# A change to a kernel

A Trainium2 kernel in raw Bass. Each change is traced through the code before it is run; then its result is given, and at the end why.

## The inputs

From the reference program:

~~~python
kernel_name = 'mk_cond_resid_d4_seqx_r4_c012d0'
~~~

The reference program's inputs, by name, type and shape:

~~~text
x: float32 [64, 64, 512]
itok_B_0_15: int32 [64]
itok_B_0_6: int32 [64]
itok_Bx257_0_4111: int32 [64, 257]
itok_B_37_3939: int32 [64]
itok_B_0_7: int32 [64]
fside_8xS_0: float32 [8, 64]
L0_cond_W: float32 [16, 512, 512]
L0_cond_b: float32 [16, 512]
L1_cond_W: float32 [512, 512]
L1_cond_A: float32 [8, 16, 512]
L1_cond_Bm: float32 [8, 512, 16]
L1_cond_scalings: float32 [8]
L2_cond_Wq: float32 [512, 512]
L2_cond_Wk: float32 [256, 512]
L2_cond_Wv: float32 [256, 512]
L2_cond_Wo: float32 [512, 512]
L2_cond_q_norm_scale: float32 [64]
L2_cond_k_norm_scale: float32 [64]
L2_cond_k_blocks: float32 [4112, 4, 16, 64]
L2_cond_v_blocks: float32 [4112, 4, 16, 64]
L3_cond_weights: float32 [8, 64, 64]
~~~

## The kernel

This version passes the check below. Parts that the changes do not touch are left out, as marked.

~~~python
import concourse.bass as bass
from concourse import mybir
from contextlib import ExitStack
F32 = mybir.dt.float32
F32R = mybir.dt.float32r
I32 = mybir.dt.int32
ALU = mybir.AluOpType
ACT = mybir.ActivationFunctionType
AX = mybir.AxisListType
NB, T, D = 64, 64, 512
P = 128
DC = D // P
NP = NB // 2
NE, NA, RANK, NS = 16, 8, 16, 8
H, G, HD = 8, 4, 64
GP = G // 2
BLK, NSLOT, NBLK = 16, 257, 4112
WIN = 256
NK = WIN + T
# ... lines 20 to 24 left out
PREP_STEP = NP - 22
# ... lines 26 to 28 left out
NONE = 60000
BIG = float(2.0 ** 100)
NEGLEN = WIN + WSLOT * BLK
# ... lines 32 to 40 stand in the diff
CS0 = TAB0 + 2 * 2 * 4 * 32
def build(nc, a):
    ctx = ExitStack()
    with ctx:
        def sb(name, shape, dt=F32, scope=ctx):
            return scope.enter_context(nc.sbuf_tensor(name, shape, dt))
        def sem(name):
            return ctx.enter_context(nc.semaphore(name))
        new_rows = nc.dram_tensor("new_rows", (NB * T, KVD), F32).ap()
        x2_dram = nc.dram_tensor("x2_dram", (NP, P, D), F32).ap()
        q_dram = nc.dram_tensor("q_dram", (NB, P, GP * P), F32).ap()
        writer = nc.dram_tensor("writer", (NBLK, BLK), I32).ap()
# ... lines 53 to 66 stand in the diff
        kvl_row = sb("kvl_row", [P, NB], I32)
        ad_row = sb("ad_row", [P, NB], I32)
        fcols = sb("fcols", [P, 12])
# ... lines 70 to 85 left out
        rows = [sb(f"rows{i}", [P, ROWLEN]) for i in range(2)]
# ... lines 87 to 95 left out
        kv = ring[:, :].rearrange("p (s c n) -> p s c n", s=KV_SLOTS, c=3)
# ... lines 97 to 113 left out
        with ExitStack() as first:
            w1_hi, w1_lo = (sb(n, [P, DC, D], F32R, first) for n in ("w1_hi", "w1_lo"))
            wqkv_hi, wqkv_lo = (sb(n, [P, DC, D + KVD], F32R, first) for n in ("wqkv_hi", "wqkv_lo"))
            lora_a = sb("lora_a", [P, DC, P], F32, first)
            lora_b = sb("lora_b", [P, D], F32, first)
            x1t = sb("x1t", [P, DC, P], F32, first)
# ... lines 120 to 135 stand in the diff
        sbias = sb("sbias", [P, 2, 1])
        ps = [ctx.enter_context(nc.psum_tensor(f"ps{i}", [P, 512], F32)) for i in range(8)]
        ps_l0, ps_t2, ps_t3, ps_t1, ps_q, ps_kv, ps_la, ps_l1 = ps
        ps_s, ps_kt, ps_pt, ps_pt2, ps_o, ps_x = ps[0:2], ps[2], ps[3:5], ps[5], ps[6], ps[7]
        ld_ids, ld_small, ld_w1, ld_wqkv, ld_late, ld_wo = (sem(n) for n in (
            "ld_ids", "ld_small", "ld_w1", "ld_wqkv", "ld_late", "ld_wo"))
        cols_i, win_idx_ready, win_loaded = sem("cols_i"), sem("win_idx_ready"), sem("win_loaded")
        dv = sem("dv")
        pool_set, gains_ready = sem("pool_set"), sem("gains_ready")
        runs_stored, runs_loaded, none_stored = sem("runs_stored"), sem("runs_loaded"), sem("none_stored")
        merged_ready, writer_stored, table_loaded = sem("merged_ready"), sem("writer_stored"), sem("table_loaded")
        rows_ready, idx_t, idx_ready = sem("rows_ready"), sem("idx_t"), sem("idx_ready")
        ld_in = [sem(f"ld_in{i}") for i in range(2)]
        ld_w0 = [sem(f"ld_w0{i}") for i in range(4)]
        l0_done, t1_done, la_done, h_done = sem("l0_done"), sem("t1_done"), sem("la_done"), sem("h_done")
        t2_done, qkv_done, t3_done = sem("t2_done"), sem("qkv_done"), sem("t3_done")
        x1_ready, xam_ready, x2_ready = sem("x1_ready"), sem("xam_ready"), sem("x2_ready")
        ss_ready, ab_ready = sem("ss_ready"), sem("ab_ready")
        wo_hi_ready, wo_lo_ready, othi_ready = sem("wo_hi_ready"), sem("wo_lo_ready"), sem("othi_ready")
        w_hi_ready, w1_lo_ready, wqkv_lo_ready = sem("w_hi_ready"), sem("w1_lo_ready"), sem("wqkv_lo_ready")
        x1hi_ready, x1lo_ready, x2hi_ready, x2lo_ready = (sem(n) for n in ("x1hi_ready", "x1lo_ready", "x2hi_ready", "x2lo_ready"))
        x1t_ready, qt_ready, sqv_ready = sem("x1t_ready"), sem("qt_ready"), sem("sqv_ready")
        xb_ready, tab_ready, rms_a, rms_ready = sem("xb_ready"), sem("tab_ready"), sem("rms_a"), sem("rms_ready")
        rot_sum, rot_ready = sem("rot_sum"), sem("rot_ready")
        st_x2 = [sem(f"st_x2{i}") for i in range(2)]
        st_kv = [sem(f"st_kv{i}") for i in range(2)]
        st_q = [sem(f"st_q{i}") for i in range(2)]
        ld_q = [sem(f"ld_q{i}") for i in range(4)]
        ld_pair = [sem(f"ld_pair{i}") for i in range(2)]
        g_old = [sem(f"g_old{i}") for i in range(KV_SLOTS)]
# ... lines 166 to 173 stand in the diff
        SMALL_DMAS = 10
        IN_DMAS = 6
        PAIR_DMAS = 5
        def loop(eng, step, slots, first, end, last):
            for n in range(first):
                step(n, n // slots, n % slots)
            with eng.Fori(first // slots, last // slots) as j:
                for s in range(slots):
                    step(j * slots + s, j, s)
            for n in range(last, end):
                step(n, n // slots, n % slots)
        def on(n, lag, count):
            return not isinstance(n, int) or 0 <= n - lag < count
        def wait(eng, semaphore, value):
            if not isinstance(value, int) or value > 0:
                eng.wait_ge(semaphore, value)
        waits_passed = {"pool": sem("pool_waits_passed"), "dve": sem("dve_waits_passed")}
# ... lines 191 to 196 left out
        def _(sp):
# ... lines 198 to 232 left out
            def phase_one(k, j, s):
                if on(k, 0, NP):
                    load_in(k, j, s)
                if on(k, 3, NP):
                    t = (s + 1) % 2
                    sp.wait_ge(x2_ready, k - 2)
                    sp.dma_start(x2_dram[bass.ds(k - 3, 1)].rearrange("o p d -> (o p) d"), x2[:, t, :]).then_inc(st_x2[t], 16)
                if on(k, 4, NP):
                    sp.wait_ge(rot_ready, k - 3)
                    sp.wait_ge(sqv_ready, k - 3)
# ... lines 243 to 250 stand in the diff
            sp.dma_start(tok_dram, tok1[0:NB, :]).then_inc(runs_stored, 16)
            sp.dma_start(blk_dram, win_f[0:NB, 1, 0:RUNS]).then_inc(runs_stored, 16)
# ... lines 253 to 255 left out
            sp.dma_start(tok_row.rearrange("p r o -> p (r o)"), tok_dram.rearrange("b n -> (b n)").partition_broadcast(P)).then_inc(
                runs_loaded, 16)
            sp.dma_start(blk_row[:, :], blk_dram.rearrange("b n -> (b n)").partition_broadcast(P)).then_inc(runs_loaded, 16)
            with sp.Fori(2, NP // 2) as j:
                for s in range(2):
                    phase_one(j * 2 + s, j, s)
            sp.wait_ge(merged_ready, 1)
            sp.dma_start(wo_stage, a["wo"]).then_inc(ld_wo, 16)
            for k in range(NP, NP + 4):
                phase_one(k, k // 2, k % 2)
            for s in range(2):
# ... lines 267 to 272 stand in the diff
                             q_dram[bass.ds(b, 1)].rearrange("o p n -> (o p) n")).then_inc(ld_q[s], 16)
            for b in range(2):
                load_queries(b, b)
            def phase_two(b, j, s):
                if on(b, -2, NB):
                    load_queries(b + 2, (s + 2) % 4)
                if s % 2 == 0 and on(b, 6, NB):
                    k, t = (b // 2 if isinstance(b, int) else j * 2 + s // 2) - 3, 1 - s // 2
                    sp.wait_ge(x4_ready, k + 1)
                    sp.dma_start(a["out"][bass.ds(k, 1)].rearrange("o p d -> (o p) d"), x4[:, t, :]).then_inc(st_out[t], 16)
                if s % 2 == 0 and on(b, 2, NB):
                    k, t = (b // 2 if isinstance(b, int) else j * 2 + s // 2) - 1, 1 - s // 2
                    wait(sp, x4_ready, k - 1)
                    sp.dma_start(x2_in[:, t, :], x2_dram[bass.ds(k, 1)].rearrange("o p d -> (o p) d")).then_inc(ld_pair[t], 16)
# ... lines 287 to 299 left out
        def _(pool):
# ... lines 301 to 329 left out
            def phase_one(k, j, s):
                if on(k, 2, NP):
                    pool.wait_ge(ss_ready, k - 1)
                    nc.gpsimd.tensor_tensor(rms[:, s, :], ss[:, s, :], neg_half[:, :], ALU.pow).then_inc(rms_ready, 1)
                    pool.wait_ge(ab_ready, k - 1)
                    wait(pool, rot_ready, k - 2)
                    nc.gpsimd.tensor_tensor(rot[:, :, :], rot_a[:, :, :], rot_b[:, :, :], ALU.add).then_inc(rot_sum, 1)
                    pool.wait_ge(rot_sum, k - 1)
                    pool.wait_ge(rms_ready, k - 1)
                    wait(pool, t3_done, k - 3)
                    wait(pool, st_kv[s], 16 * (j - 1))
                    nc.gpsimd.tensor_tensor(q_rot[:, s, :].rearrange("p (g d) -> p g d", d=HD), rot[:, 0:8, :],
                                            rms[:, s, 0:8].unsqueeze(2).to_broadcast([P, 8, HD]), ALU.mult)
                    nc.gpsimd.tensor_tensor(kv_out[:, s, 0:256].rearrange("p (g d) -> p g d", d=HD), rot[:, 8:12, :],
                                            rms[:, s, 8:12].unsqueeze(2).to_broadcast([P, 4, HD]), ALU.mult).then_inc(rot_ready, 1)
                if on(k, -1, NP):
                    sum_x_bias(k + 1, j + s, 1 - s)
                if on(k, 0, NP):
                    wait(pool, ab_ready, k - 1)
                    nc.gpsimd.tensor_tensor(tab[:, s, :, :, :].rearrange("p w f n -> p w (f n)"),
                                            gains[:, :, :, :].rearrange("p w f n -> p w (f n)"),
                                            cs[:, s, :].unsqueeze(1).to_broadcast([P, 2, P]), ALU.mult).then_inc(tab_ready, 1)
                if isinstance(k, int) and k in SIDE:
# ... lines 353 to 366 stand in the diff
                    pool.wait_ge(pv_done, PV_INCS * (b - KV_SLOTS + 1))
# ... lines 368 to 373 stand in the diff
                                        in_offset=bass.IndirectOffsetOnAxis(ap=idx[0:OWN, b, 4:5], axis=0)).then_inc(g_new[s], 16)
                pool.wait_ge(g_old[s], 32 * (b // KV_SLOTS + 1))
                for c in range(2):
# ... lines 377 to 383 stand in the diff
            for b in range(NB):
                gather_new(b)
                if b + KV_AHEAD < NB:
                    gather_old(b + KV_AHEAD)
        @block.tensor
        def _(pe):
            def phase_one(k, j, s):
                r = 1 - s
                if on(k, 0, NP):
# ... lines 393 to 396 left out
                    for c in range(DC):
                        for h in range(2):
                            last = nc.tensor.matmul(ps_l0[T * h:T * h + T, :], xt[:, s, c, T * h:T * h + T],
                                                    w0[:, 2 * s + h, c * D:(c + 1) * D], start=(c == 0), stop=(c == DC - 1))
                    last.then_inc(l0_done, 1)
                if on(k, 1, NP):
                    pe.wait_ge(x2_ready, k)
                    wait(pe, x2lo_ready, k - 1)
                    for c in range(DC):
                        last = nc.tensor.transpose(ps_t2[:, c * P:(c + 1) * P], x2[:, r, c * P:(c + 1) * P], ident[:, :])
                    last.then_inc(t2_done, 1)
                if isinstance(k, int) and k == NP:
# ... lines 409 to 416 stand in the diff
                    wait(pe, qt_ready, k - 2)
                    for c in range(DC):
                        last = nc.tensor.transpose(ps_t3[:, c * P:(c + 1) * P], q_rot[:, s, c * P:(c + 1) * P], ident[:, :])
                    last.then_inc(t3_done, 1)
                if on(k, 0, NP):
# ... lines 422 to 425 left out
                    for c in range(DC):
                        last = nc.tensor.transpose(ps_t1[:, c * P:(c + 1) * P], x1[:, s, c * P:(c + 1) * P], ident[:, :])
                    last.then_inc(t1_done, 1)
                if on(k, 1, NP):
# ... lines 430 to 440 left out
                    for ps_out, n0 in ((ps_q, 0), (ps_kv, D)):
                        for c in range(DC):
                            nc.tensor.matmul(ps_out[:, :], x2t_lo[:, c, :], wqkv_hi[:, c, n0:n0 + D], start=False, stop=False)
                        for c in range(DC):
                            last = nc.tensor.matmul(ps_out[:, :], x2t_hi[:, c, :], wqkv_lo[:, c, n0:n0 + D], start=False, stop=(c == DC - 1))
                    last.then_inc(qkv_done, 1)
                if on(k, 0, NP):
                    pe.wait_ge(x1t_ready, k + 1)
                    wait(pe, xam_ready, k)
                    for c in range(DC):
                        last = nc.tensor.matmul(ps_la[:, 0:P], lora_a[:, c, :], x1t[:, c, :], start=(c == 0), stop=(c == DC - 1))
                    last.then_inc(la_done, 1)
# ... lines 453 to 463 left out
                    nc.tensor.matmul(ps_l1[:, :], xam[:, s, :], lora_b[:, :], start=False, stop=True).then_inc(h_done, 1)
            loop(pe, phase_one, 2, 4, NP + 2, NP)
            pe.wait_ge(idx_ready, 1)
            pe.wait_ge(x2_ready, NP)
# ... lines 468 to 482 stand in the diff
            def phase_two(b, j, s):
                r = (s - 1) % KV_SLOTS
# ... lines 485 to 487 left out
                def scores(g):
                    wait(pe, sm_ready, G * b + g - 1)
                    if g % 2 == 0:
# ... lines 491 to 522 stand in the diff
                        for n, (o_part, w_part) in enumerate(((ot_hi, wo_hi), (ot_hi, wo_lo), (ot_lo, wo_hi))):
                            last = nc.tensor.matmul(ps_x[:, :], o_part[:, pair_s, c, :], w_part[:, c, :],
                                                    start=(c == 0 and n == 0), stop=(c == DC - 1 and n == 2))
                    return last
                if on(b, 0, NB):
# ... lines 528 to 541 stand in the diff
                        pe.wait_ge(wo_hi_ready, 1)
                        pe.wait_ge(wo_lo_ready, 1)
                    wait(pe, x4_ready, pair)
                    project(range(DC // 2))
# ... lines 546 to 556 stand in the diff
                    nc.tensor.matmul(ps_x[:, :], bd[:, pair_s, :], x3[:, pair_s, :], start=True, stop=True).then_inc(l3_done, 1)
            loop(pe, phase_two, KV_SLOTS, KV_SLOTS, NB + 3, NB - KV_SLOTS)
        @block.scalar
        def _(act):
            act.wait_ge(ld_w1, 4 * 16)
            nc.scalar.activation(w1_hi[:, :, :], w1_stage, ACT.Copy).then_inc(w_hi_ready, 1)
            def phase_one(k, j, s):
                r = 1 - s
                if on(k, 1, NP):
                    act.wait_ge(t2_done, k)
                    wait(act, qkv_done, k - 1)
                    nc.scalar.activation(x2t_hi[:, :, :].rearrange("p c t -> p (c t)"), ps_t2[:, :], ACT.Copy).then_inc(x2hi_ready, 1)
                if on(k, 2, NP):
                    act.wait_ge(t3_done, k - 1)
                    wait(act, st_q[s], 16 * j - 16)
                    nc.scalar.activation(q_t[:, s, :, :, :], ps_t3[:, :].rearrange("p (c h t) -> p h c t", c=DC, h=2),
                                         ACT.Copy).then_inc(qt_ready, 1)
                if on(k, 0, NP):
                    act.wait_ge(t1_done, k + 1)
                    wait(act, h_done, k)
                    nc.scalar.activation(x1t_hi[:, :, :].rearrange("p c t -> p (c t)"), ps_t1[:, :], ACT.Copy).then_inc(x1hi_ready, 1)
                    nc.scalar.activation(x1t[:, :, :].rearrange("p c t -> p (c t)"), ps_t1[:, :], ACT.Copy).then_inc(x1t_ready, 1)
                if isinstance(k, int) and k == 0:
                    act.wait_ge(ld_wqkv, 3 * 16)
                    nc.scalar.activation(wqkv_hi[:, :, :], wqkv_stage, ACT.Copy).then_inc(w_hi_ready, 1)
                if on(k, 2, NP):
                    act.wait_ge(qt_ready, k - 1)
                    act.dma_start(q_dram[bass.ds(k * 2 - 4, 2)].rearrange("h p n -> p h n"),
                                  q_t[:, s, :, :, :].rearrange("p h c t -> p h (c t)")).then_inc(st_q[s], 16)
                if on(k, 1, NP):
                    act.wait_ge(qkv_done, k)
                    wait(act, ss_ready, k - 1)
                    nc.scalar.activation(sq[:, 0:8, :].rearrange("p g d -> p (g d)"), ps_q[:, :], ACT.Square)
                    nc.scalar.activation(sq[:, 8:12, :].rearrange("p g d -> p (g d)"), ps_kv[:, 0:256], ACT.Square)
                    wait(act, st_kv[r], 16 * (j - 1 + s))
                    nc.scalar.activation(kv_out[:, r, 256:512], ps_kv[:, 256:512], ACT.Copy).then_inc(sqv_ready, 1)
            loop(act, phase_one, 2, 4, NP + 2, NP)
# ... lines 594 to 600 stand in the diff
            nc.scalar.activation(wo_hi[:, :, :], wo_stage, ACT.Copy).then_inc(wo_hi_ready, 1)
            for p in range(GP):
                copy_keys(0, 0, p)
# ... lines 604 to 627 stand in the diff
                    copy_keys(b + 1, s + 1, 1)
# ... lines 629 to 635 stand in the diff
            loop(act, phase_two, 4, 4, NB + 1, NB - 4)
        @block.vector
        def _(dve):
            chain = [0]
            def link(ins):
                chain[0] += 1
# ... lines 642 to 648 stand in the diff
            link(V.tensor_scalar(icol[:, 3:4], icol[:, 2:3], 4, None, ALU.logical_shift_right))
            link(V.tensor_scalar(icol[:, 6:7], icol[:, 0:1], 4, None, ALU.logical_shift_right))
            link(V.tensor_tensor(icol[:, 4:5], icol[:, 3:4], fcols[:, BROW:BROW + 1], ALU.add))
            V.tensor_tensor(icol[:, 5:6], icol[:, 6:7], fcols[:, BROW:BROW + 1], ALU.add).then_inc(win_idx_ready, 1)
            link(V.tensor_scalar(scol[:, 1:2], icol[:, 0:1], float(WIN), None, ALU.is_ge))
            link(V.tensor_tensor(scol[:, 2:3], scol[:, 1:2], icol[:, 1:2], ALU.mult))
            link(V.scalar_tensor_tensor(icol[:, 7:8], icol[:, 0:1], float(WIN), scol[:, 2:3], ALU.min, ALU.add))
            for n in range(BITS):
                link(V.tensor_scalar(icol[:, 8:9], icol[:, 7:8], n, 1, ALU.logical_shift_right, ALU.bitwise_and))
                link(V.tensor_copy(bits[:, n:n + 1], icol[:, 8:9]))
            link(V.tensor_copy(scol[:, 3:4], icol[:, 1:2]))
            link(V.tensor_scalar(tmp1[:, :], mrow[:, :], scol[:, 3:4], None, ALU.subtract))
            link(V.tensor_scalar(tok1[:, :], tmp1[:, :], fcols[:, BCOL:BCOL + 1], None, ALU.add))
# ... lines 662 to 668 stand in the diff
                    link(V.tensor_scalar(gains[:, w, f, :], gain_in[:, w, 32 * half:32 * half + 32], g * sign, None, ALU.mult))
            V.tensor_copy(scol[:, 4:5], scol[:, 3:4]).then_inc(gains_ready, 1)
# ... lines 671 to 708 left out
            def shift_rows(part):
                for i in range(3 * part, 3 * part + 3):
                    n = BITS - 1 - i
                    size = NK + 2 ** n - 1
                    src, dst = rows[i % 2], rows[(i + 1) % 2]
# ... lines 714 to 727 stand in the diff
            for m in range(3):
                for part in range(MERGE_PARTS):
                    SIDE[PREP_STEP + MERGE_PARTS * m + part] = lambda m=m, part=part: merge_runs(m, part)
            def phase_one(k, j, s):
                r = 1 - s
                if on(k, 0, NP):
                    dve.wait_ge(l0_done, k + 1)
                    dve.wait_ge(xb_ready, k + 1)
                    wait(dve, t1_done, k - 1)
                    wait(dve, x2_ready, k - 1)
                    V.tensor_tensor(x1[:, s, :], ps_l0[:, :], xb[:, s, :], ALU.add).then_inc(x1_ready, 1)
                if on(k, 1, NP):
                    dve.wait_ge(x2hi_ready, k)
                    V.tensor_tensor(x2t_lo[:, :, :].rearrange("p c t -> p (c t)"), ps_t2[:, :],
                                    x2t_hi[:, :, :].rearrange("p c t -> p (c t)").bitcast(F32), ALU.subtract).then_inc(x2lo_ready, 1)
                if on(k, 0, NP):
                    dve.wait_ge(x1t_ready, k + 1)
                    V.tensor_tensor(x1t_lo[:, :, :], x1t[:, :, :], x1t_hi[:, :, :].bitcast(F32), ALU.subtract).then_inc(x1lo_ready, 1)
                if isinstance(k, int) and k in SIDE:
                    SIDE[k]()
                if on(k, 0, NP):
                    dve.wait_ge(la_done, k + 1)
                    wait(dve, h_done, k - 1)
                    V.tensor_tensor(xam[:, s, :].rearrange("p (h t) -> p h t", h=2), ps_la[:, 0:P].rearrange("p (h t) -> p h t", h=2),
                                    lora_mask[:, bass.ds(k * 2, 2)].unsqueeze(2).to_broadcast([P, 2, T]), ALU.mult).then_inc(xam_ready, 1)
                if on(k, 1, NP):
                    dve.wait_ge(sqv_ready, k)
                    wait(dve, rms_ready, k - 2)
                    V.tensor_reduce(ss[:, r, :], sq[:, :, :], AX.X, ALU.add).then_inc(rms_a, 1)
                    dve.wait_ge(rms_a, k)
                    V.tensor_scalar(ss[:, r, :], ss[:, r, :], 1.0 / HD, EPS, ALU.mult, ALU.add).then_inc(ss_ready, 1)
                    dve.wait_ge(tab_ready, k)
                    wait(dve, rot_sum, k - 1)
                    for w, src, g0, n in ((0, ps_q, 0, 8), (1, ps_kv, 8, 4)):
                        u = src[:, 0:n * HD].rearrange("p (g d) -> p g d", d=HD)
                        t = tab[:, r, w, :, :]
                        V.tensor_tensor(rot_a[:, g0:g0 + n, :], u, t[:, 0:2, :].rearrange("p f n -> p (f n)").unsqueeze(1).to_broadcast(
                            [P, n, HD]), ALU.mult)
                        V.tensor_tensor(rot_b[:, g0:g0 + n, 0:32], u[:, :, 32:64], t[:, 2, :].unsqueeze(1).to_broadcast([P, n, 32]), ALU.mult)
                        last = V.tensor_tensor(rot_b[:, g0:g0 + n, 32:64], u[:, :, 0:32], t[:, 3, :].unsqueeze(1).to_broadcast([P, n, 32]),
                                               ALU.mult)
                    last.then_inc(ab_ready, 1)
                if on(k, 0, NP):
                    dve.wait_ge(h_done, k + 1)
                    wait(dve, t2_done, k - 1)
                    wait(dve, st_x2[s], 16 * j)
                    V.tensor_tensor(x2[:, s, :], ps_l1[:, :], x1[:, s, :], ALU.add).then_inc(x2_ready, 1)
# ... lines 775 to 791 stand in the diff
                    V.tensor_tensor(ot_lo[:, t, :, T * h:T * h + T], ps_o[:, 0:2 * P].rearrange("p (c t) -> p c t", c=2 * GP),
                                    ot_hi[:, t, :, T * h:T * h + T].bitcast(F32), ALU.subtract).then_inc(ot_ready, 1)
                turn = s % 2 == 0 and on(b, 4, NB)
                pair, pair_s = (b // 2 if isinstance(b, int) else j * 2 + s // 2) - 2, s // 2
# ... lines 796 to 821 stand in the diff
                    dve.wait_ge(ld_pair[pair_s], PAIR_DMAS * 16 * j)
                    V.tensor_tensor(x3[:, pair_s, :], ps_x[:, :], x2_in[:, pair_s, :], ALU.add).then_inc(x3_ready, 1)
# ... lines 824 to 827 left out
                if turn:
# ... lines 829 to 831 left out
                    V.scalar_tensor_tensor(x4[:, pair_s, :], ps_x[:, :], sbias[:, pair_s, 0:1], x3[:, pair_s, :],
                                           ALU.add, ALU.add).then_inc(x4_ready, 1)
            loop(dve, phase_two, 4, 8, NB + 3, NB - 4)
def kernel(x, itok_B_0_15, itok_B_0_6, itok_Bx257_0_4111, itok_B_37_3939, itok_B_0_7, fside_8xS_0, L0_cond_W, L0_cond_b,
# ... lines 836 to 840 left out
    A = np.ascontiguousarray
# ... lines 842 to 850 left out
    arrays = {
# ... lines 852 to 867 left out
        "wv": A(np.asarray(L2_cond_Wv).reshape(G * HD, DC, P).transpose(2, 1, 0)),
        "wo": A(wo.reshape(P, DC, D)),
        "kvrows": A(kvrows),
        "w3": A(np.asarray(L3_cond_weights)),
        "b3": A(np.asarray(fside_8xS_0)[:, :, None]),
# ... lines 873 to 883 stand in the diff
    angle = np.arange(NSLOT * BLK, dtype=np.float32)[:, None] * inv.astype(np.float32)
    cos, sin = np.cos(angle).astype(np.float32), np.sin(angle).astype(np.float32)
    arrays.update({
        "fcols": fcols,
# ... lines 888 to 895 stand in the diff
    aps = {n: nc.dram_tensor("in_" + n, v.shape, mybir.dt.from_np(v.dtype), kind="ExternalInput").ap() for n, v in arrays.items()}
    aps["out"] = nc.dram_tensor("out", (NP, P, D), F32, kind="ExternalOutput").ap()
    build(nc, aps)
    r = run_bass_kernel_spmd(nc, [{"in_" + n: v for n, v in arrays.items()}], core_ids=[0])
    return r.results[0]["out"].reshape(NB, T, D)
~~~

## The check

Each version is built for the chip and then run in the instruction-level simulator with its race detector on. The run must end, and the outputs must be finite and agree with the reference within bounds. A version can fail by a data race, a semaphore race, a deadlock, NaN or inf, wrong values, a read of memory that it has not written, or a refusal by the build. The simulator fills memory that was never written with NaN and refuses most reads of bytes that still belong to an earlier tile.

## Change 1, to the kernel above

~~~diff
--- before.py
+++ after.py
@@ -32,9 +32,10 @@
 BITS = 9
 ROWLEN = NK + 2 ** BITS
 KV_SLOTS = 8
-KV_AHEAD = 2
-PV_INCS = 2
-OWN = T
+KV_AHEAD = 4
+KV_EARLY = 2
+PV_INCS = 1
+OWN = P
 XT0 = 4 * DC * D
 ROT0 = XT0 + 2 * DC * P
 TAB0 = ROT0 + 3 * 12 * HD
@@ -53,14 +54,13 @@
         tok_dram = nc.dram_tensor("tok_dram", (NB, RUNS * BLK), F32).ap()
         blk_dram = nc.dram_tensor("blk_dram", (NB, RUNS), F32).ap()
         ident = sb("ident", [P, P])
-        band = sb("band", [P, NK])
-        neg_iota = sb("neg_iota", [P, NK])
+        iota = sb("iota", [P, WIN])
         gains = sb("gains", [P, 2, 4, 32])
         gain_in = sb("gain_in", [P, 2, HD])
         ids_sb = sb("ids_sb", [1, 3, NB], I32)
         lora_mask = sb("lora_mask", [P, NB])
         neg_half = sb("neg_half", [P, 12])
-        thr = sb("thr", [P, NB])
+        first_key = sb("first_key", [P, NB])
         idx = sb("idx", [P, NB, 5], I32)
         scol = sb("scol", [P, 24])
         icol = sb("icol", [P, 16], I32)
@@ -120,16 +120,16 @@
             x1t_hi, x1t_lo, x2t_hi, x2t_lo = (sb(n, [P, DC, P], F32R, first) for n in ("x1t_hi", "x1t_lo", "x2t_hi", "x2t_lo"))
         q_in = sb("q_in", [P, 4, GP, P])
         wo_hi, wo_lo = (sb(n, [P, DC, D], F32R) for n in ("wo_hi", "wo_lo"))
-        kt = sb("kt", [P, 2, GP, NK])
+        kt = sb("kt", [P, 2, GP, T + NK])
         big = sb("big", [P, 2 * 2 * G * NK])
         sm = big[:, 0:2 * G * NK].rearrange("p (s g n) -> p s g n", s=2, g=G)
-        prob = big[:, 2 * G * NK:].rearrange("p (s g n) -> p s g n", s=2, g=G)
-        mask = sb("mask", [P, 2, NK])
+        prob = big[:, 2 * G * NK:].rearrange("p (s n) -> p s n", s=2)
+        mask = sb("mask", [P, 2, T + NK])
         neg_max = sb("neg_max", [P, 2, G])
         row_sum = sb("row_sum", [P, 2, G])
         recip = sb("recip", [P, 2, G])
         pt = sb("pt", [P, 2, 2, 2, P])
-        pt2 = sb("pt2", [T, 2, 2, P])
+        pt2 = sb("pt2", [P, 2, P])
         ot_hi, ot_lo = (sb(n, [P, 2, DC, P], F32R) for n in ("ot_hi", "ot_lo"))
         x2_in, x3, x4 = x_in, bias_in, x1
         bd = sb("bd", [P, 2, P])
@@ -166,8 +166,9 @@
         g_new = [sem(f"g_new{i}") for i in range(KV_SLOTS)]
         s_done, kt_done, pt_done, pv_done = sem("s_done"), sem("kt_done"), sem("pt_done"), sem("pv_done")
         wo_done, l3_done = sem("wo_done"), sem("l3_done")
+        ld_mask = sem("ld_mask")
         mask_ready, sm_ready, recip_ready = sem("mask_ready"), sem("sm_ready"), sem("recip_ready")
-        pt_ready, pt2_ready, ot_ready = sem("pt_ready"), sem("pt2_ready"), sem("ot_ready")
+        pt0_ready, pt1_ready, pt2_ready, ot_ready = sem("pt0_ready"), sem("pt1_ready"), sem("pt2_ready"), sem("ot_ready")
         x3_ready, x4_ready = sem("x3_ready"), sem("x4_ready")
         e_ready, kt_ready, prob_ready = sem("e_ready"), sem("kt_ready"), sem("prob_ready")
         st_out = [sem(f"st_out{i}") for i in range(2)]
@@ -243,8 +244,7 @@
                     sp.dma_start(new_rows[bass.ds((k - 4) * P, P), :], kv_out[:, s, :]).then_inc(st_kv[s], 16)
             for k in range(2, 4):
                 phase_one(k, k // 2, k % 2)
-            sp.dma_start(band[:, :], a["band"]).then_inc(ld_late, 16)
-            sp.dma_start(neg_iota[:, :], a["negiota"]).then_inc(ld_late, 16)
+            sp.dma_start(iota[:, :], a["iota"].partition_broadcast(P)).then_inc(ld_late, 16)
             sp.wait_ge(pool_set, 1)
             sp.dma_start(writer.rearrange("n o -> (n o)").rearrange("(p m) -> p m", p=P), none_i[:, :]).then_inc(none_stored, 16)
             sp.wait_ge(cols_i, 1)
@@ -267,6 +267,9 @@
                 sp.wait_ge(st_q[s], NP // 2 * 16)
                 sp.wait_ge(st_x2[s], NP // 2 * 16)
             sp.wait_ge(pool_set, 3)
+            for s in range(2):
+                sp.dma_start(mask[:, s, 0:T], a["own"]).then_inc(ld_mask, 16)
+                sp.dma_start(mask[:, s, NK:], a["own"]).then_inc(ld_mask, 16)
             def load_queries(b, s):
                 wait(sp, s_done, b * G - 3 * G if not isinstance(b, int) or b >= 4 else 0)
                 sp.dma_start(q_in[:, s, :, :].rearrange("p g m -> p (g m)"),
@@ -353,14 +356,6 @@
                     SIDE[k]()
             sum_x_bias(0, 0, 0)
             pool.wait_ge(gains_ready, 1)
-            loop(pool, phase_one, 2, 4, NP + 2, PREP_STEP)
-            pool.wait_ge(idx_ready, 1)
-            pool.wait_ge(l0_done, NP)
-            pool.wait_ge(h_done, NP)
-            pool.wait_ge(qkv_done, NP)
-            nc.gpsimd.memset(bd[:, :, :], 0.0).then_inc(pool_set, 1)
-            pool.wait_ge(rot_ready, NP)
-            pool.wait_ge(tab_ready, NP)
             def gather_old(b):
                 s = b % KV_SLOTS
                 if b >= KV_SLOTS:
@@ -368,6 +363,17 @@
                 for c in range(2):
                     pool.indirect_dma_start(out=kv[:, s, c, :], out_offset=None, in_=a["kvrows"],
                                             in_offset=bass.IndirectOffsetOnAxis(ap=idx[:, b, c:c + 1], axis=0)).then_inc(g_old[s], 16)
+            loop(pool, phase_one, 2, 4, NP + 1, PREP_STEP)
+            pool.wait_ge(idx_ready, 1)
+            pool.wait_ge(l0_done, NP)
+            for b in range(KV_EARLY):
+                gather_old(b)
+            phase_one(NP + 1, (NP + 1) // 2, (NP + 1) % 2)
+            pool.wait_ge(h_done, NP)
+            pool.wait_ge(qkv_done, NP)
+            nc.gpsimd.memset(bd[:, :, :], 0.0).then_inc(pool_set, 1)
+            pool.wait_ge(rot_ready, NP)
+            pool.wait_ge(tab_ready, NP)
             def gather_new(b):
                 s = b % KV_SLOTS
                 pool.indirect_dma_start(out=kv[0:OWN, s, 2, :], out_offset=None, in_=new_rows,
@@ -377,7 +383,7 @@
                     pool.indirect_dma_start(out=kv[:, s, c, :], out_offset=None, in_=new_rows,
                                             in_offset=bass.IndirectOffsetOnAxis(ap=idx[:, b, 2 + c:3 + c], axis=0),
                                             bounds_check=NB * T - 1, oob_is_err=False).then_inc(g_new[s], 16)
-            for b in range(KV_AHEAD):
+            for b in range(KV_EARLY, KV_AHEAD):
                 gather_old(b)
             for s in range(2):
                 pool.wait_ge(st_kv[s], NP // 2 * 16)
@@ -409,8 +415,7 @@
                     pe.wait_ge(rows_ready, 1)
                     pe.wait_ge(x1hi_ready, NP)
                     for c in range(3):
-                        n = P if c < 2 else T
-                        last = nc.tensor.transpose(ps_t1[0:n, c * P:(c + 1) * P], rows[1][:, c * P:c * P + n], ident[:, :])
+                        last = nc.tensor.transpose(ps_t1[:, c * P:(c + 1) * P], rows[1][:, c * P:(c + 1) * P], ident[:, :])
                     last.then_inc(idx_t, 1)
                 if on(k, 2, NP):
                     pe.wait_ge(rot_ready, k - 1)
@@ -468,15 +473,15 @@
             pe.wait_ge(ab_ready, NP)
             pe.wait_ge(sqv_ready, NP)
             pe.wait_ge(qt_ready, NP)
-            pe.wait_ge(ld_late, 2 * 16)
+            own_kt = ps_kt[:, 0:T + NK].rearrange("p (n t) -> p n t", t=T)[:, 0::5, :]
             def transpose_keys(b, j, s, p):
                 if p == 0:
                     pe.wait_ge(g_old[s], 32 * (j + 1))
                     pe.wait_ge(g_new[s], 48 * (j + 1))
                 wait(pe, kt_ready, 2 * b + p)
-                for c in range(3):
-                    n = P if c < 2 else T
-                    last = nc.tensor.transpose(ps_kt[:, c * P:c * P + n], kv[0:n, s, c, p * P:(p + 1) * P], ident[0:n, 0:n])
+                for c in range(2):
+                    nc.tensor.transpose(ps_kt[:, T + c * P:T + (c + 1) * P], kv[:, s, c, p * P:(p + 1) * P], ident[:, :])
+                last = nc.tensor.transpose(own_kt, kv[:, s, 2, p * P:(p + 1) * P], ident[:, :])
                 last.then_inc(kt_done, 1)
             for p in range(GP):
                 transpose_keys(0, 0, 0, p)
@@ -491,32 +496,38 @@
                         pe.wait_ge(kt_ready, 2 * b + g // 2 + 1)
                     if g == 0:
                         pe.wait_ge(ld_q[s % 4], 16 * (j * 2 + s // 4 + 1))
-                    r0 = HD * (g % 2)
-                    nc.tensor.matmul(ps_s[g % 2][:, 0:NK], q_in[r0:r0 + HD, s % 4, g // 2, :], kt[r0:r0 + HD, s % 2, g // 2, :],
+                    r0, k0 = HD * (g % 2), T * (1 - g % 2)
+                    nc.tensor.matmul(ps_s[g % 2][:, 0:NK], q_in[r0:r0 + HD, s % 4, g // 2, :], kt[r0:r0 + HD, s % 2, g // 2, k0:k0 + NK],
                                      start=True, stop=True).then_inc(s_done, 1)
-                def transpose_probs(p):
-                    pe.wait_ge(prob_ready, G * b - G + 2 * p + 2)
-                    wait(pe, pt_ready, 2 * b - 3 + p)
-                    wait(pe, pt2_ready, 2 * b - 2 + p)
-                    for q in range(2):
-                        for c in range(3):
-                            n = P if c < 2 else T
-                            dst = ps_pt[p][:, (q * 2 + c) * P:(q * 2 + c + 1) * P] if c < 2 else \
-                                ps_pt2[0:T, (p * 2 + q) * P:(p * 2 + q + 1) * P]
-                            last = nc.tensor.transpose(dst, prob[:, r % 2, 2 * p + q, c * P:c * P + n], ident[:, :])
+                def transpose_probs():
+                    for p, copied in ((0, pt0_ready), (1, pt1_ready)):
+                        pe.wait_ge(prob_ready, G * b - G + 2 * p + 2)
+                        wait(pe, copied, b - 1)
+                        for q in range(2):
+                            for c in range(2):
+                                last = nc.tensor.transpose(ps_pt[p][:, (q * 2 + c) * P:(q * 2 + c + 1) * P],
+                                                           prob[:, r % 2, (5 * p + 3 * q + c) * P:(5 * p + 3 * q + c + 1) * P], ident[:, :])
+                        last.then_inc(pt_done, 1)
+                    wait(pe, pt2_ready, b - 1)
+                    for p in range(GP):
+                        last = nc.tensor.transpose(ps_pt2[:, p * P:(p + 1) * P], prob[:, r % 2, (5 * p + 2) * P:(5 * p + 3) * P], ident[:, :])
                     last.then_inc(pt_done, 1)
-                def values(p):
-                    pe.wait_ge(pt_ready, 2 * b - 1 + p)
-                    pe.wait_ge(pt2_ready, 2 * b - 1 + p)
-                    if p == 0:
-                        wait(pe, ot_ready, b - 1)
-                    for c in range(3):
-                        n = P if c < 2 else T
+                def values():
+                    pe.wait_ge(pt0_ready, b)
+                    pe.wait_ge(pt1_ready, b)
+                    pe.wait_ge(pt2_ready, b)
+                    wait(pe, ot_ready, b - 1)
+                    for p in range(GP):
+                        for c in range(2):
+                            for q in range(2):
+                                v0 = G * HD + (2 * p + q) * HD
+                                nc.tensor.matmul(ps_o[HD * q:HD * q + HD, p * P:(p + 1) * P], kv[:, r, c, v0:v0 + HD], pt[:, p, q, c, :],
+                                                 start=(c == 0 and p == 0), stop=False, skip_group_check=True)
+                    for p in range(GP):
                         for q in range(2):
-                            rhs = pt[:, p, q, c, :] if c < 2 else pt2[:, p, q, :]
                             v0 = G * HD + (2 * p + q) * HD
-                            last = nc.tensor.matmul(ps_o[HD * q:HD * q + HD, p * P:(p + 1) * P], kv[0:n, r, c, v0:v0 + HD], rhs,
-                                                    start=(c == 0), stop=(c == 2))
+                            last = nc.tensor.matmul(ps_o[HD * q:HD * q + HD, p * P:(p + 1) * P], kv[T * q:T * q + T, r, 2, v0:v0 + HD],
+                                                    pt2[T * q:T * q + T, p, :], start=False, stop=(p == GP - 1), skip_group_check=True)
                     last.then_inc(pv_done, 1)
                 def project(chunks):
                     for c in chunks:
@@ -528,14 +539,12 @@
                     scores(0)
                     scores(1)
                 if on(b, 1, NB):
-                    transpose_probs(0)
+                    transpose_probs()
                 if on(b, 0, NB):
                     scores(2)
                     scores(3)
                 if on(b, -1, NB):
                     transpose_keys(b + 1, j + (s == KV_SLOTS - 1), (s + 1) % KV_SLOTS, 0)
-                if on(b, 1, NB):
-                    transpose_probs(1)
                 if first_half:
                     pe.wait_ge(ot_ready, 2 * pair + 2)
                     if isinstance(b, int) and b == 3:
@@ -546,11 +555,9 @@
                 if second_half:
                     project(range(DC // 2, DC)).then_inc(wo_done, 1)
                 if on(b, 1, NB):
-                    values(0)
+                    values()
                 if on(b, -1, NB):
                     transpose_keys(b + 1, j + (s == KV_SLOTS - 1), (s + 1) % KV_SLOTS, 1)
-                if on(b, 1, NB):
-                    values(1)
                 if second_half:
                     pe.wait_ge(x3_ready, pair + 1)
                     pe.wait_ge(ld_pair[pair_s], PAIR_DMAS * 16 * (j * 2 + s // 4))
@@ -594,7 +601,7 @@
             def copy_keys(b, s, p):
                 act.wait_ge(kt_done, 2 * b + p + 1)
                 wait(act, s_done, G * b - G if not isinstance(b, int) or b >= 2 else 0)
-                nc.scalar.activation(kt[:, s % 2, p, :], ps_kt[:, 0:NK], ACT.Copy).then_inc(kt_ready, 1)
+                nc.scalar.activation(kt[:, s % 2, p, :], ps_kt[:, 0:T + NK], ACT.Copy).then_inc(kt_ready, 1)
             act.wait_ge(ld_wo, 16)
             act.wait_ge(h_done, NP)
             act.wait_ge(qkv_done, NP)
@@ -604,24 +611,24 @@
             def phase_two(b, j, s):
                 def exps(g):
                     act.wait_ge(sm_ready, G * b + g + 1)
-                    wait(act, pt_done, 2 * b - 2)
-                    nc.scalar.activation(prob[:, s % 2, g, :], sm[:, s % 2, g, :], ACT.Exp, bias=neg_max[:, s % 2, g:g + 1],
+                    wait(act, pt_done, 3 * b - 3)
+                    nc.scalar.activation(prob[:, s % 2, g * NK:(g + 1) * NK], sm[:, s % 2, g, :], ACT.Exp, bias=neg_max[:, s % 2, g:g + 1],
                                          scale=-1.0, accum_out=row_sum[:, s % 2, g:g + 1]).then_inc(e_ready, 1)
-                def copy_own(p):
-                    act.wait_ge(pt_done, 2 * b - 1 + p)
-                    wait(act, pv_done, 2 * b - 3 + p)
-                    nc.scalar.activation(pt2[:, p, :, :].rearrange("p q t -> p (q t)"),
-                                         ps_pt2[0:T, p * 2 * P:(p + 1) * 2 * P], ACT.Copy).then_inc(pt2_ready, 1)
+                def copy_second():
+                    act.wait_ge(pt_done, 3 * b - 1)
+                    wait(act, pv_done, b - 1)
+                    nc.scalar.activation(pt[:, 1, :, :, :].rearrange("p q c t -> p (q c t)"), ps_pt[1][:, :], ACT.Copy).then_inc(pt1_ready, 1)
+                def copy_own():
+                    act.wait_ge(pt_done, 3 * b)
+                    nc.scalar.activation(pt2[:, :, :].rearrange("p q t -> p (q t)"), ps_pt2[:, 0:GP * P], ACT.Copy).then_inc(pt2_ready, 1)
                 if on(b, 0, NB):
                     exps(0)
                     exps(1)
                 if on(b, 1, NB):
-                    copy_own(0)
+                    copy_second()
+                    copy_own()
                 if on(b, 0, NB):
                     exps(2)
-                if on(b, 1, NB):
-                    copy_own(1)
-                if on(b, 0, NB):
                     exps(3)
                 if on(b, -1, NB):
                     copy_keys(b + 1, s + 1, 0)
@@ -629,7 +636,7 @@
                 if on(b, 1, NB):
                     pair = (b - 1) // 2 if isinstance(b, int) else j * 2 + (s - 1) // 2
                     h = (s - 1) % 2
-                    act.wait_ge(pv_done, 2 * b)
+                    act.wait_ge(pv_done, b)
                     wait(act, wo_done, pair - 1)
                     nc.scalar.activation(ot_hi[:, ((s - 1) % 4) // 2, :, T * h:T * h + T],
                                          ps_o[:, 0:2 * P].rearrange("p (c t) -> p c t", c=2 * GP), ACT.Copy).then_inc(othi_ready, 1)
@@ -642,7 +649,7 @@
                 ins.then_inc(dv, 1)
                 dve.wait_ge(dv, chain[0])
             V = nc.vector
-            BCOL, ACOL, BROW, R0 = 0, 1, 2, 3
+            BCOL, ACOL, BROW, R0, TCOL = 0, 1, 2, 3, 6
             dve.wait_ge(ld_small, SMALL_DMAS * 16)
             link(V.tensor_scalar(icol[:, 1:2], icol[:, 0:1], BLK - 1, None, ALU.bitwise_and))
             link(V.tensor_scalar(icol[:, 2:3], icol[:, 0:1], float(WIN), 0.0, ALU.subtract, ALU.max))
@@ -662,7 +669,8 @@
             link(V.scalar_tensor_tensor(tok1[:, :], tmp1[:, :], 0.0, tok1[:, :], ALU.is_ge, ALU.mult))
             link(V.scalar_tensor_tensor(tok1[:, :], tmp1[:, :], float(T - 1), tok1[:, :], ALU.is_le, ALU.mult))
             link(V.tensor_scalar(lora_mask[:, :], ad_row[:, :], fcols[:, ACOL:ACOL + 1], scol[:, 0:1], ALU.is_equal, ALU.mult))
-            link(V.tensor_scalar(thr[:, :], kvl_row[:, :], -BIG, BIG * WIN, ALU.mult, ALU.add))
+            link(V.tensor_scalar(first_key[:, :], kvl_row[:, :], -1.0, float(WIN), ALU.mult, ALU.add))
+            link(V.tensor_scalar(first_key[:, :], first_key[:, :], fcols[:, TCOL:TCOL + 1], None, ALU.max))
             link(V.tensor_scalar(gain_in[:, :, :], gain_in[:, :, :], 1.0, None, ALU.add))
             for w, g in ((0, -1.0 / 16.0), (1, 1.0)):
                 for f, half, sign in ((0, 0, 1.0), (1, 1, 1.0), (2, 1, -1.0), (3, 0, 1.0)):
@@ -714,14 +722,14 @@
                     link(V.tensor_tensor(shifted[:, 0:size], src[:, 2 ** n:2 ** n + size], src[:, 0:size], ALU.subtract))
                     link(V.scalar_tensor_tensor(dst[:, 0:size], shifted[:, 0:size], bits[:, n:n + 1], src[:, 0:size], ALU.mult, ALU.add))
                 if part == 2:
+                    link(V.tensor_copy(rows[1][:, NK:NK + T], rows[1][:, WIN:NK]))
                     V.tensor_copy(scol[:, 7:8], scol[:, 3:4]).then_inc(rows_ready, 1)
             def take_indices():
                 dve.wait_ge(idx_t, 1)
                 tview = ps_t1[:, :].rearrange("p (c w b) -> p c w b", c=4, w=2)
                 for c, w, col in ((0, 0, 0), (1, 0, 1), (0, 1, 2), (1, 1, 3)):
                     V.tensor_copy(idx[:, :, col], tview[:, c, w, :])
-                V.memset(idx[T:P, :, 4], 0)
-                V.tensor_copy(idx[0:T, :, 4], tview[0:T, 2, 1, :]).then_inc(idx_ready, 1)
+                V.tensor_copy(idx[:, :, 4], tview[:, 2, 1, :]).then_inc(idx_ready, 1)
             SIDE = {2: take_tables, ROW_STEP: make_rows, NP: take_indices}
             for part in range(3):
                 SIDE[ROW_STEP + 1 + part] = lambda part=part: shift_rows(part)
@@ -775,17 +783,18 @@
             loop(dve, phase_one, 2, 4, NP + 2, PREP_STEP)
             def make_mask(b, s):
                 wait(dve, sm_ready, G * b - G)
-                V.scalar_tensor_tensor(mask[:, s % 2, :], neg_iota[:, :], thr[:, bass.ds(b, 1)], band[:, :],
-                                       ALU.add, ALU.max).then_inc(mask_ready, 1)
-            dve.wait_ge(ld_late, 2 * 16)
+                V.tensor_scalar(mask[:, s % 2, T:NK], iota[:, :], first_key[:, bass.ds(b, 1)], BIG,
+                                ALU.is_lt, ALU.mult).then_inc(mask_ready, 1)
+            dve.wait_ge(ld_late, 16)
+            dve.wait_ge(ld_mask, 4 * 16)
             make_mask(0, 0)
             dve.wait_ge(wo_hi_ready, 1)
             V.tensor_tensor(wo_lo[:, :, :], wo_stage, wo_hi[:, :, :].bitcast(F32), ALU.subtract).then_inc(wo_lo_ready, 1)
             def phase_two(b, j, s):
-                def copy_probs(p):
-                    dve.wait_ge(pt_done, 2 * b - 1 + p)
-                    wait(dve, pv_done, 2 * b - 3 + p)
-                    V.tensor_copy(pt[:, p, :, :, :].rearrange("p q c t -> p (q c t)"), ps_pt[p][:, :]).then_inc(pt_ready, 1)
+                def copy_first():
+                    dve.wait_ge(pt_done, 3 * b - 2)
+                    wait(dve, pv_done, b - 1)
+                    V.tensor_copy(pt[:, 0, :, :, :].rearrange("p q c t -> p (q c t)"), ps_pt[0][:, :]).then_inc(pt0_ready, 1)
                 def split_outputs():
                     dve.wait_ge(othi_ready, b)
                     h, t = (s - 1) % 2, ((s - 1) % 4) // 2
@@ -796,26 +805,25 @@
                 def masked(g):
                     dve.wait_ge(s_done, G * b + g + 1)
                     wait_alone(dve, "dve", e_ready, G * b + g - 2 * G + 1)
-                    V.tensor_tensor_reduce(sm[:, s % 2, g, :], ps_s[g % 2][:, 0:NK], mask[:, s % 2, :], 1.0, 3.0e38,
+                    k0 = T * (1 - g % 2)
+                    V.tensor_tensor_reduce(sm[:, s % 2, g, :], ps_s[g % 2][:, 0:NK], mask[:, s % 2, k0:k0 + NK], 1.0, 3.0e38,
                                            ALU.add, ALU.min, accum_out=neg_max[:, s % 2, g:g + 1]).then_inc(sm_ready, 1)
                 if on(b, 0, NB):
                     dve.wait_ge(mask_ready, b + 1)
                     masked(0)
                     masked(1)
                 if on(b, 1, NB):
-                    copy_probs(0)
+                    copy_first()
                 if on(b, 0, NB):
                     masked(2)
                     masked(3)
-                if on(b, 1, NB):
-                    copy_probs(1)
                 if on(b, 0, NB):
                     dve.wait_ge(e_ready, G * b + G)
                     wait(dve, prob_ready, G * b - G)
                     V.reciprocal(recip[:, s % 2, :], row_sum[:, s % 2, :]).then_inc(recip_ready, 1)
                     dve.wait_ge(recip_ready, b + 1)
                     for g in range(G):
-                        V.tensor_scalar(prob[:, s % 2, g, :], prob[:, s % 2, g, :], recip[:, s % 2, g:g + 1], None,
+                        V.tensor_scalar(prob[:, s % 2, g * NK:(g + 1) * NK], prob[:, s % 2, g * NK:(g + 1) * NK], recip[:, s % 2, g:g + 1], None,
                                         ALU.mult).then_inc(prob_ready, 1)
                 if turn:
                     dve.wait_ge(wo_done, pair + 1)
@@ -873,11 +881,12 @@
     }
     row = np.arange(P)
     b, half = row % NB, row // NB
-    i, t = np.arange(NK)[None, :], (row % T)[:, None]
+    i, t = np.arange(T)[None, :], (row % T)[:, None]
     fcols = np.zeros((P, 12), np.float32)
     fcols[:, 0] = T * b + 1
     fcols[:, 1] = row // RANK
     fcols[:, 2] = b * NWIN
+    fcols[:, 6] = row % T + 1
     for m in range(3):
         fcols[:, 3 + m] = RUNS * b + 2 * m + half
     inv = np.float32(1.0) / np.float32(10000.0) ** (np.arange(HD // 2, dtype=np.float32) / np.float32(HD // 2))
@@ -888,8 +897,8 @@
         "mrow": A(np.broadcast_to(np.arange(RUNS * BLK, dtype=np.float32), (P, RUNS * BLK))),
         "runrow": A(np.broadcast_to(np.arange(NRUN, dtype=np.float32), (P, NRUN))),
         "ident": np.eye(P, dtype=np.float32),
-        "band": np.where((i > t) & (i <= WIN + t), 0.0, BIG).astype(np.float32),
-        "negiota": A(np.broadcast_to(-BIG * i, (P, NK)).astype(np.float32)),
+        "own": np.where(i <= t, 0.0, BIG).astype(np.float32),
+        "iota": np.arange(WIN, dtype=np.float32),
         "rope": A(np.concatenate([cos, cos, sin, sin], axis=1)),
     })
     nc = bacc.Bacc("TRN2", target_bir_lowering=False, num_devices=1)
~~~

### Trace

1. The hunks in order.
 - Constants: `KV_AHEAD` 4, `KV_EARLY` 2, `PV_INCS` 1, `OWN = P`.
 - Buffers: `iota`, `first_key` replace `band`, `neg_iota`, `thr`; `kt` and `mask` become 384 wide; `prob` becomes flat [P,2,1280]; `pt2` becomes [P,2,128].
 - Semaphores: `ld_mask`, `pt0_ready`, `pt1_ready`.
 - SP: one `ld_late` load, four `ld_mask` loads.
 - Pool: `gather_old` for 0 and 1 before `phase_one(NP + 1)`, 2 and 3 after.
 - PE: full index transposes; `own_kt`; scores offset by k0; three `pt_done` per block; one `pv_done` per block.
 - ACT and DVE: new copies and counts, the mask, duplicated index row, `idx[:, :, 4]` on all partitions.
 - Host: `fcols[:, 6]`, `own`, `iota`.

2. Space. Persistent bytes per partition change by -1280 - 1280 + 1024 = -1536. After the first scope: `kt` +1024, `mask` +512, `pt2` -1024, so +512. The sum falls by 1024 bytes when the second set is the larger, and falls otherwise too.

3. Is the key order consistent? `kt` holds own 0:64, window 64:320, own 320:384. For g even k0 = 64: window, then own. For g odd k0 = 0: own, then window. `mask` uses the same k0. Row g of `prob` starts at 320g. For p = 0, q = 0 window blocks are 0 and 1 (columns 0:256); block 2 (256:384) is own of g=0 and own of g=1; q = 1 window starts at 320+64 = 384, block 3. For p = 1 everything shifts by 640 = 5 blocks. The indices `5 * p + 3 * q + c` and `5 * p + 2` match.

4. Who writes the second own copy? `tensor_copy(rows[1][:, NK:NK + T], rows[1][:, WIN:NK])` follows the i = 8 shift, where dst is rows[1] and size is 320; `link` orders both sides. ROWLEN is 832, so 384 fits. The transpose c = 2 reads 256:384, all written. `tview[:, 2, 1, :]` takes input rows 64:128 and fills idx column 4 on 128 partitions; partition 64+t repeats partition t. The own gather then writes kv[0:128, s, 2], so rows 64:128 are defined.

5. `own_kt`: 384 columns as six groups of 64, step 5, gives groups 0 and 5, columns 0:64 and 320:384. The 128 transposed rows split as rows 0:64 and 64:128. With the two window transposes at 64:320, all 384 columns are written before ACT reads them. The output is fp32 in one bank, strided only between runs of 64.

6. Mask arithmetic. The old form kept i > t, i <= 256 + t and i >= 256 - kvl. The new window masks i < max(256 - kvl, t + 1), where column 6 is row % 64 + 1. Own keeps i <= t. `is_lt` then `mult` by 2^100 yields 0 or BIG. These agree.

7. Do the mask loads land on live memory? `mask` reuses memory of the first scope. SP issues them after `pool_set` 3, which Pool raises after `h_done` NP and `qkv_done` NP, and those are the last PE readers of the first-scope weights. DVE waits `ld_mask` 64 = 4 × 16 before the first mask. SP's wait depends on no phase-two work of DVE, so no cycle. `ld_late` now has one DMA and DVE waits 16.

8. Early gathers. Slots 0 and 1 are ring words 0:3072. `XT0 = 4 * DC * D` = 8192 shows that w0 fills 0:8192. Pool has waited `l0_done` NP, the last w0 read, and `idx_ready`. Slots 2 and 3 end at word 6144, also within w0. The stage for wo is in left-out lines, yet it is loaded while w0 is still streaming and needs 2048 words, so it cannot share 0:8192; what remains for rot, tab and cs is at 9216 on.

9. Can Pool's earlier stop deadlock? It runs k = 32 before waiting for `idx_ready`. DVE's side job at k = 32 needs `idx_t`; PE issues those transposes before its `rot_ready` 31 wait, which Pool k = 32 supplies anyway. DVE reaches it with `x2hi_ready` 32. PE's l0 at k = 31 supplies the rest. Pool's k = 33 work is needed only by later steps. No cycle.

10. Ring reuse. `gather_old(8)` waits `pv_done` 1, the values of block 0. At b = 20, Pool asks for `gather_old(24)` at pv_done 17, blocks 0..16, slot 0 last used by block 16. PE reaches values(16) at step 17, needing only blocks up to 18 gathered, which Pool issued. At the end `gather_old(63)` waits 56. It closes.

11. Probability counts. At step b PE transposes block b-1, giving pt_done 3b-2, 3b-1, 3b. Step 1: DVE waits 1, ACT 2 and 3. Step 20: 58, 59, 60. Step 64: 190, 191, 192. Exps at b wait 3b-3, which covers block b-2 in the same prob slot. `ps_pt[0]`, `ps_pt[1]`, `ps_pt2` each wait for their own copy at b-1. Copies into pt wait `pv_done` b-1; `copy_own` lacks that wait but follows `copy_second` on ACT, whose queue passes it in order.

12. Order at step 20: PE does scores 0 and 1, all transposes (prob_ready 78, then 80, from DVE step 19), scores 2 and 3, keys 0, projection, values, keys 1, then the matmul that raises `l3_done`. ACT does exps 0 and 1, both copies, exps 2 and 3, key copies 0 and 1, then outputs at pv_done 20. Key copy 1 needs PE keys 1, after values, and values needs the three copies already made. `ot_ready` 19 comes after `othi_ready` 19. No cycle on the printed lines.

13. Accumulation in ps_o. Start is set only at p = 0, c = 0, for q = 0 (partitions 0:64) and q = 1 (64:128), different quadrants. The Trainium skill's PSUM page says start clears bits over the whole bank for the quadrants written, so the p = 1 columns have clear bits and overwrite first, then accumulate. No later start intervenes before pv_done. Own rows of q lie at partitions 64q in both kv and pt2.

14. Do the own matmuls collide? q = 0 uses row tile 0, q = 1 row tile 64, one bank. The PSUM page measures a collision for different row tiles in one bank × quadrant; here outputs lie in quadrants 0-1 and 2-3. The quoted vendor guide is stricter, naming the bank, but the measured rule is not met.

15. Weighing: layout, mask, counts and aliases all close. The riskiest new accesses are the grouped output `own_kt` and the row-64 matmuls into `ps_o`; the first is covered by its 2 × 64 columns, the second by the disjoint quadrants `HD * q:HD * q + HD`. The forecast is that the version passes, with some doubt about builder checks that are not printed.

Verdict before the run: it passes the check (chance of passing: 84 in 100).

### Result

The version passed the check. It also gave the right result on a Trainium2 chip.

## Why change 1 passed

A near version failed with a data race:

~~~text
RaceCondition: Single-core race (core 0)
WRITE(mask) without proper synchronization with prior op READ(wqkv_lo) which is PE instruction #69, but this WRITE is only synchronized with PE instructions through #37. The current op is SDMA packets on HWDGE queue of SP (qSPDynamicHW) engines 0,1,2,3,4,5,6,7,8,9,10,11,12,13,14,15 (#52 on engine 0).
Prior Instruction I-2819 :  PE Matmult out=[dt.float32@ps5_set:[[512, 128], [1, 512]]] in=[dt.float32r@wqkv_lo_set+3584:[[4096, 128], [1, 512]], dt.float32r@x2t_hi_set+384:[[512, 128], [1, 128]]] start_tensor_calc=False stop_tensor_calc=True tile_size=(128, 128) tile_position=(0, 0)  update:S[qkv_done]++1
[cut]
~~~

From that version to this one (the hunks that bear on the fault; 6 others are left out):

~~~diff
--- before.py
+++ after.py
@@ -245,7 +246,4 @@
                 phase_one(k, k // 2, k % 2)
             sp.dma_start(iota[:, :], a["iota"].partition_broadcast(P)).then_inc(ld_late, 16)
-            for s in range(2):
-                sp.dma_start(mask[:, s, 0:T], a["own"]).then_inc(ld_late, 16)
-                sp.dma_start(mask[:, s, NK:], a["own"]).then_inc(ld_late, 16)
             sp.wait_ge(pool_set, 1)
             sp.dma_start(writer.rearrange("n o -> (n o)").rearrange("(p m) -> p m", p=P), none_i[:, :]).then_inc(none_stored, 16)
@@ -270,4 +268,7 @@
                 sp.wait_ge(st_x2[s], NP // 2 * 16)
             sp.wait_ge(pool_set, 3)
+            for s in range(2):
+                sp.dma_start(mask[:, s, 0:T], a["own"]).then_inc(ld_mask, 16)
+                sp.dma_start(mask[:, s, NK:], a["own"]).then_inc(ld_mask, 16)
             def load_queries(b, s):
                 wait(sp, s_done, b * G - 3 * G if not isinstance(b, int) or b >= 4 else 0)
~~~

The easiest place to break is `mask`. It reuses bytes of the first scope, where `wqkv_lo` lives. SP therefore may write the own triangles into it only after the last matmul that reads those weights. The code ensures this: Pool waits `qkv_done` NP and `h_done` NP, then its memset of `bd` raises `pool_set`. SP waits `pool_set` 3 and only then issues the four `mask` loads on `ld_mask`. DVE waits `4 * 16` on that semaphore before `make_mask(0, 0)`.

The near version issued the same four loads right after the `iota` load, before the SP loop over the middle steps. The message shows the result: an SP-queue DMA writes `mask` while ordered only after PE instruction #37, and the unordered earlier access is PE #69, a matmul reading `wqkv_lo` that increments `qkv_done`. `iota` could stay early, since it is allocated before the first scope.

The near version differs in two more places: blocks 2 and 3 were gathered before Pool's `h_done` and `qkv_done` waits, and `pt2_ready` was waited after the window matmuls. The message names neither, and no run isolates them.

The trace in hindsight. The forecast was right. Step 7 decided it: `pool_set` 3 stands behind `qkv_done` NP, the very order that the near version's loads lacked. Step 10 holds: increment n of `pv_done` covers blocks 0 to n-1, and at b = 20 the code gathers block `b + KV_AHEAD` = 24, which waits for 24 - 8 + 1 = 17, that is blocks 0..16, and block 16 is the last user of slot 0. Step 8 rested on left-out lines for the place of the wo stage. Step 2 gave only the change in space, not the absolute total. The run settles the doubts on `own_kt`, the grouped `ps_o` matmuls and the builder's checks; the chip run gave right values for the row-64 matmuls of step 14.

To carry over. When a load into a buffer that reuses a closed scope's bytes is moved or added, check that its issuing queue has already waited on the last reader of the old tensors, not only that the consumer waits for the load.
